# A change to a kernel

A Trainium2 kernel in raw Bass. Each change is traced through the code before it is run; then its result is given, and at the end why.

## The inputs

From the reference program:

~~~python
kernel_name = 'mk_metaformer_d4_conv_nhwc128_r4_2532b5'
~~~

The reference program's inputs, by name, type and shape:

~~~text
x: float32 [1, 128, 128, 32]
L0_conv_ln_in_w: float32 [32]
L0_conv_ln_in_b: float32 [32]
L0_conv_Wga: float32 [32, 32]
L0_conv_bga: float32 [32]
L0_conv_Wla: float32 [32, 32]
L0_conv_bla: float32 [32]
L0_conv_Wgb: float32 [32, 32]
L0_conv_bgb: float32 [32]
L0_conv_Wlb: float32 [32, 32]
L0_conv_blb: float32 [32]
L0_conv_ln_o_w: float32 [32]
L0_conv_ln_o_b: float32 [32]
L0_conv_Wgo: float32 [32, 32]
L0_conv_bgo: float32 [32]
L0_conv_Wlo: float32 [32, 32]
L0_conv_blo: float32 [32]
L0_ffn_gate_w: float32 [16, 32]
L0_ffn_gate_b: float32 [16]
L0_ffn_weight1: float32 [16, 33, 128]
L0_ffn_weight2: float32 [16, 129, 32]
L1_conv_mask: float32 [1, 128, 128]
L1_conv_w_ap: float32 [32, 32]
L1_conv_b_ap: float32 [32]
L1_conv_w_ag: float32 [32, 32]
L1_conv_b_ag: float32 [32]
L1_conv_w_bp: float32 [32, 32]
L1_conv_b_bp: float32 [32]
L1_conv_w_bg: float32 [32, 32]
L1_conv_b_bg: float32 [32]
L1_conv_w_g: float32 [32, 32]
L1_conv_b_g: float32 [32]
L1_conv_w_z: float32 [32, 32]
L1_conv_b_z: float32 [32]
L1_conv_ln_in_w: float32 [32]
L1_conv_ln_in_b: float32 [32]
L1_conv_ln_out_w: float32 [32]
L1_conv_ln_out_b: float32 [32]
L1_ffn_W: float32 [32, 32]
L1_ffn_V: float32 [32, 32]
L1_ffn_gamma: float32 [32]
L1_ffn_beta: float32 [32]
L2_conv_W: float32 [9, 32, 32]
L2_ffn_W: float32 [32, 32]
L2_ffn_V: float32 [32, 32]
L2_ffn_gamma: float32 [32]
L2_ffn_beta: float32 [32]
L3_conv_norm_g: float32 [32]
L3_conv_norm_b: float32 [32]
L3_conv_w1: float32 [32, 64]
L3_conv_b1: float32 [64]
L3_conv_w2: float32 [32, 64]
L3_conv_b2: float32 [64]
L3_conv_wg: float32 [32, 32]
L3_conv_bg: float32 [32]
L3_conv_onorm_g: float32 [32]
L3_conv_onorm_b: float32 [32]
L3_conv_wo: float32 [32, 32]
L3_conv_bo: float32 [32]
L3_ffn_router_w: float32 [32, 8]
L3_ffn_router_b: float32 [8]
L3_ffn_expert_w: float32 [8, 32, 32]
L3_ffn_expert_b: float32 [8, 32]
~~~

## The kernel

This version passes the check below. Parts that the changes do not touch are left out, as marked.

~~~python
from contextlib import ExitStack
import concourse.bass as bass
from concourse import mybir
from concourse.alu_op_type import AluOpType as ALU
F32 = mybir.dt.float32
I32 = mybir.dt.int32
BF16 = mybir.dt.bfloat16
ACT = mybir.ActivationFunctionType
AX = mybir.AxisListType
N = 128
C = 32
G, S = 4, 32
NC = N * C
GC = G * C
BANK = 512
Q = 8
LAG = 2
LOADS = 4
SQ = S // Q
E0, K0, H0 = 16, 8, 128
SEG = N // E0
SEGI = N // SEG
SEGT = SEGI * N
E3 = 8
SLOTS = 4
HALF_ROWS = G * C // 2
TAPS = 9
CHUNK = 16
WARM = 12
ROUNDS = ((CHUNK - WARM, WARM, 0), (0, CHUNK, WARM))
STEPS = WARM + CHUNK
STREAMS = 2
NCH = NC // CHUNK
NS = NCH // STREAMS
NCH_N = N // CHUNK
NS_N = NCH_N // STREAMS
STREAM_ORDER = ((0, 1), (1, 0))
ROWCH = N // CHUNK
ROWS_S = ROWCH // STREAMS
GENERAL_ROUNDS = G * NCH - 1
GENERAL_SCANS = ROWCH - 1
EPS, EPS_C = 1e-5, 1e-6
# ... lines 43 to 49 stand in the diff
FIXED_TOL = 2.0 ** -22
SCAN_TOL = 2.0 * FIXED_TOL
PAR = {}
_at = 0
for _name, _count in (
    [(f"{l}_w", 160) for l in ("L0", "L1", "L3")] + [(f"{l}_wo", 32) for l in ("L0", "L1", "L3")]
    + [(f"{l}_{v}", 1) for l in ("L0", "L1", "L3") for v in ("lnw", "lnb", "low", "lob")]
    + [("gate", E0), ("gate_b", 1), ("conv", TAPS * C)]
    + [(f"{l}_{v}", n) for l in ("R1", "R2") for v, n in (("W", C), ("VT", C), ("gamma", 1), ("beta", 1))]
    + [("router", E3), ("expert", E3 * C)]
):
    PAR[_name] = (_at, _count)
    _at += _count
NPAR = _at
ROW = {}
_at = 0
for _name, _count in ([(f"{l}_b", 160) for l in ("L0", "L1", "L3")] + [(f"{l}_bo", 32) for l in ("L0", "L1", "L3")]
                      + [("router_b", E3), ("expert_b", E3 * C)]):
    ROW[_name] = (_at, _count)
    _at += _count
NROW = _at
class Stage:
    def __init__(self, name, src, dst, scratch, eps, e2):
        self.name, self.s, self.at = name, {}, {}
        self.src, self.dst, self.scratch = src, dst, scratch
        self.eps, self.e2 = eps, e2
        self.ready = None
        self.function = None
        self.banks_free = []
        self.outputs_of = None
        self.wbank = self.wcol = 0
def build(nc, x_d, par_d, row_d, mask_d, w1_d, w2_d, w2l_d, out_d):
    with ExitStack() as ctx:
        def sb(name, shape, dt=F32):
            return ctx.enter_context(nc.sbuf_tensor(name, shape, dt))
        def sem(name):
            return ctx.enter_context(nc.semaphore(name))
        XR = sb("x_rows", [N, NC])
        XC = sb("x_cols", [N, NC])
        Z = sb("z", [N, NC])
        SQR = sb("squares", [N, NC])
        ZT = sb("z_t", [GC, S, N])
        AB = sb("ab", [N, 2 * NC])
        BT = ZT
        GATE = sb("gate", [N, NC])
        SIG = sb("sig", [N, SLOTS, 2 * GC])
        TMP = sb("tmp", [N, 2, 2 * BANK])
        par = sb("par", [GC, NPAR])
        row = sb("row", [1, NROW])
        mask = sb("mask", [N, N])
        stats = sb("stats", [N, 4, N])
        moments = sb("moments", [N, Q, SQ * G, 3])
        ident = sb("ident", [N, N])
        d32 = sb("d32", [N, C])
        d16 = sb("d16", [N, E0])
        e16 = sb("e16", [E0, SEG, E0])
        m4 = sb("m4", [N, G])
        m2 = sb("m2", [N, 2])
        m8 = sb("m8", [N, SEG])
        cent = sb("cent", [GC, GC])
        same32 = sb("same32", [N, G, C])
        same16 = sb("same16", [N, SEG, E0])
        shift = sb("shift", [N, N])
        eps = sb("eps", [N, 4])
        onesf = sb("onesf", [1, N])
        warm_out = sb("warm_out", [1, 32])
        wp = {l: sb(f"wp_{l}", [GC, 2, 5 * C]) for l in TRIS}
        wo = {l: sb(f"wo_{l}", [GC, 2, GC]) for l in TRIS}
        bo = {l: sb(f"bo_{l}", [N, C]) for l in TRIS}
        scaled = {l: sb(f"scaled_{l}", [GC, 5 * C]) for l in TRIS}
        wotmp = {l: sb(f"wotmp_{l}", [GC, GC + C]) for l in TRIS}
        lnb_at = {l: sb(f"lnb_at_{l}", [C, GC]) for l in TRIS}
        last = sb("last", [C, G, C])
        fold = sb("fold", [GC, GC])
        gw = sb("gw", [GC, 2, N])
        PSUM = ctx.enter_context(nc.psum_tensor("psum", [N, 8 * BANK], F32))
        def bank(b, cols=BANK, n=1):
            return PSUM[:, b * BANK:b * BANK + (n - 1) * BANK + cols]
        def blocks(t):
            return t[:, 0:NC].rearrange("p (g s c) -> p g s c", g=G, s=S)
        def pcol(name, rows=GC):
            a, n = PAR[name]
            return par[0:rows, a:a + n]
        def prow(name):
            a, n = ROW[name]
            return row[0:1, a:a + n]
# ... lines 136 to 141 stand in the diff
        const_dve = sem("const_dve")
        const_act = sem("const_act")
        X_LOADED = [[(x_in[q * LOADS // Q], 16 * G)] for q in range(Q)]
        families = {
            "norm": "moments:8 std:8 rstd:8 centred:8 z:8",
            "turn": "zt_ps:8 zt:8",
            "weights": "w_half:4 w_dve:4 w_pe:1",
            "ones": "one:8",
            "tri": "zt_ps:8 zt:8 proj:32 sig:32 gate:32 lin:32 k_ps:8 k_act:4 k_dve:4 kt_ps:8 kt:8"
                   " o_ps:8 o_sq:8 o_sum:8 o_std:8 o_rstd:8 o_rg:8 o_mul:8 xg:8 xb:8 done:8",
            "turn_x": "ps:8 act:4 dve:4",
            "rec": "w_half:2 w_dve:1 w_pe:1 wx_ps:8 wx:8 bn:4 bnc:2 bn_ps:3 std1:1 bnw:5 step_ps:56 step_y0:29 step_y1:29 edge_ps:2"
                   " edge:3 chk:4 chk_ps:1 flag:2 y_ps:8 done:8",
        }
        shared = {}
        def stage(name, kinds, own="", src=None, dst=None, scratch=None, eps=0, e2=0.0):
            L = Stage(name, src, dst, scratch, eps, e2)
            for kind in kinds.split():
                if kind not in shared:
                    shared[kind] = [0, {}]
                    for word in families[kind].split():
                        shared[kind][1][word.split(":")[0]] = sem(f"{kind}_{word.split(':')[0]}")
                before, sems = shared[kind]
                shared[kind][0] += 1
                for word in families[kind].split():
                    key, n = word.split(":")
                    L.s[key], L.at[key] = sems[key], before * int(n)
            for key in own.split():
                L.s[key], L.at[key] = sem(f"{name}_{key}"), 0
            return L
        def wait_all(eng, levels):
            for s, v in levels:
                eng.wait_ge(s, v)
        t0 = stage("L0", "norm weights ones tri", "bt_ps bt_act bt_dve", src=XC, scratch=XR, eps=0, e2=EPS)
        f0 = stage("F0", "norm turn", "w_dve lg_ps lg_act pad best top neg cand_ps cand fin mk_ps mk sel exp esum tot_ps tot w wt_ps"
                   " wt_act wt_dve pool_ps pl plt_ps plt h_ps h o_ps outm_ps outm y_ps done", src=XC, eps=1, e2=0.0)
        t1 = stage("L1", "norm weights ones tri", src=XC, scratch=XR, eps=0, e2=EPS)
        r1 = stage("R1", "norm turn rec", "g_ps g_y0 g_y1 g_edge_ps g_edge g_turned", src=XC, eps=1, e2=0.0)
        v1 = stage("V1", "turn_x", src=XC, dst=XR)
        sc = stage("SC", "norm turn", "pads w_dve w_pool conv row0 row1 kept size chk chk_ps flag g_conv g_row0 g_row1 g_turned"
                   " y_ps done", src=XR, eps=2, e2=0.0)
        v2 = stage("V2", "turn_x", src=XR, dst=XC)
        r2 = stage("R2", "norm turn rec", "g_ps g_y0 g_y1 g_edge_ps g_edge g_turned", src=XC, eps=1, e2=0.0)
        t3 = stage("L3", "norm weights ones tri", src=XC, scratch=XR, eps=0, e2=EPS)
        f3 = stage("F3", "norm ones turn", "w_dve w_pe rank hot rt_ps top diff sg e_ps e_mul e_half e_last e_quart e_sum done", src=XC, eps=1, e2=0.0)
        x_done = lambda L: [(L.s["done"], L.at["done"] + S // 4)]
        x_chunks = lambda L: [[(L.s["done"], L.at["done"] + q + 1)] for q in range(Q)]
        turned = lambda L: [(L.s["act"], L.at["act"] + 4), (L.s["dve"], L.at["dve"] + 4)]
        t0.ready = X_LOADED
        f0.ready = x_chunks(t0)
        t1.ready = [[(f0.s["done"], min(2 * (q % 4) + 2 + SEGI * (q // 4), SEGI // 2))] for q in range(Q)]
        r1.ready = x_chunks(t1)
        v1.ready = x_done(r1)
        sc.ready = [turned(v1)] * Q
        v2.ready = x_done(sc)
        r2.ready = [turned(v2)] * Q
        t3.ready = x_chunks(r2)
        f3.ready = x_chunks(t3)
        for L in (t0, t1, t3, f3):
            L.function = ACT.Sigmoid
        f0.function = ACT.Exp
        f0.outputs_of, r1.outputs_of = t0, t1
        t3.banks_free = x_done(r2)
        f3.early_banks_free = [(t3.s["o_mul"], t3.at["o_mul"] + S // 4 - 2)]
        f3.banks_free = [(t3.s["o_mul"], t3.at["o_mul"] + S // 4)]
        def ln_parts():
            return [stats[:, k, :].rearrange("p (q s g) -> p q s g", q=Q, g=G) for k in (0, 3)]
# ... lines 209 to 214 left out
        LN_STEPS = Q + LAG
        def last_channel(L):
            return C - 1 if "one" in L.s else C
        def ln_dve_step(dve, L, u):
            X4 = by_block(L.src) if L is sc else blocks(L.src).rearrange("p g s c -> p s g c")
            Z4 = by_block(Z)
            STD, RSTD = ln_parts()
            q, before = u, u - 1
            if 0 <= q < Q:
                wait_all(dve, L.ready[q])
                for s in range(SQ):
                    for g in range(0, G, 2):
                        k = s * G + g
                        m = dve.bn_stats(moments[:, q, k:k + 2, :].rearrange("p k m -> p (k m)"),
                                         X4[:, SQ * q + s, g:g + 2, :].rearrange("p g c -> p c g"))
                m.then_inc(L.s["moments"], 1)
            if 0 <= before < Q:
                r, c = slice(SQ * before, SQ * u), last_channel(L)
                dve.wait_ge(L.s["std"], L.at["std"] + before + 1)
                dve.reciprocal(RSTD[:, before], STD[:, before]).then_inc(L.s["rstd"], 1)
                dve.wait_ge(L.s["moments"], L.at["moments"] + before + 1)
                dve.tensor_tensor(Z4[:, r, :, 0:c], X4[:, r, :, 0:c],
                                  ln_moment(before, 1).unsqueeze(3).to_broadcast([N, SQ, G, c]), ALU.subtract)\
                    .then_inc(L.s["centred"], 1)
        def ln_act_step(act, L, u):
            STD, _ = ln_parts()
            q = u
            if 0 <= q < Q:
# ... lines 243 to 245 left out
                if q == Q - 1 and L.function is not None:
                    warm_table(act, L.function)
            q = u - LAG
            if 0 <= q < Q:
                act.wait_ge(L.s["zt_ps"], L.at["zt_ps"] + q + 1)
                dst = ZT[:, 4 * q:4 * q + 4, :]
                if L is sc:
                    dst = RIN[:, :, 4 * q:4 * q + 4].rearrange("p i n -> p n i")
                if L is r1 or L is r2:
                    dst = ZTIME[:, :, 4 * q:4 * q + 4].rearrange("p n s -> p s n")
                act.activation(dst, bank(q % 2).rearrange("p (s n) -> p s n", s=4), ACT.Copy).then_inc(L.s["zt"], 1)
        def ln_pool_step(pool, L, u):
            q = u - 1
            if 0 <= q < Q:
# ... lines 260 to 267 left out
        def ln_dve(dve, L):
            for u in range(LN_STEPS):
                ln_dve_step(dve, L, u)
        def ln_act(act, L):
            warm_table(act, ACT.Sqrt)
            act.wait_ge(const_pool, POOL_CONSTS)
            for u in range(LN_STEPS):
                ln_act_step(act, L, u)
        def ln_pool(pool, L):
            for u in range(LN_STEPS):
# ... lines 278 to 285 left out
        def turn_pe(pe, L, b, src, ps="zt_ps", act="zt_act", dve="zt_dve"):
# ... lines 287 to 291 left out
        def turn_copy(eng, L, b, dst, done, ps="zt_ps"):
# ... lines 293 to 298 left out
        def wait_output_read(pe, L, b):
            T = L.outputs_of
            if T is not None and b % 2 == 0 and b < 6:
# ... lines 302 to 348 left out
            dve.tensor_scalar(fold[:, :].rearrange("p (g c) -> p g c", g=G), m4[:, :].unsqueeze(2).to_broadcast(g_c),
                              d32[:, C - 1:C], -1.0, ALU.mult, ALU.mult).then_inc(const_dve, 1)
            dve.wait_ge(const_dve, 10)
            dve.tensor_tensor(fold[:, :], fold[:, :], ident[:, :], ALU.add).then_inc(const_dve, 1)
            dve.tensor_tensor(m2[:, :], m4[:, 0:2], m4[:, 2:4], ALU.add).then_inc(const_dve, 1)
        def fold_biases(pe, out, w, b, lnb_at=None, w0=None):
            pe.matmul(out, fold[:, :], w, start=True, stop=False)
            if lnb_at is not None:
                pe.matmul(out, lnb_at, w0, start=False, stop=False)
            return pe.matmul(out, last[0:1, :, :], b, start=False, stop=True)
        def by_groups(w, k):
            shape = [GC, k, G, C]
            return w.rearrange("p (k c) -> p k c", k=k).unsqueeze(2).to_broadcast(shape), \
                m4[:, :].unsqueeze(1).unsqueeze(3).to_broadcast(shape)
        TRI_W = 4
        def tri_weights1_dve(dve, L):
            l, sm = L.name, L.s["w_half"]
            dve.tensor_scalar(scaled[l][:, :], pcol(f"{l}_w"), pcol(f"{l}_lnw"), None, ALU.mult).then_inc(sm, 1)
            dve.tensor_scalar(wotmp[l][:, GC:], pcol(f"{l}_wo"), pcol(f"{l}_low"), None, ALU.mult).then_inc(sm, 1)
            dve.tensor_scalar(lnb_at[l][:, :], last[:, :, :].rearrange("p g c -> p (g c)"), pcol(f"{l}_lnb", C), None,
                              ALU.mult).then_inc(sm, 1)
            dve.wait_ge(sm, L.at["w_half"] + 2)
            dve.tensor_tensor(wotmp[l][:, 0:GC].rearrange("p (g c) -> p g c", g=G),
                              wotmp[l][:, GC:].unsqueeze(1).to_broadcast([GC, G, C]),
                              m4[:, :].unsqueeze(2).to_broadcast([GC, G, C]), ALU.mult).then_inc(sm, 1)
        def tri_weights2_dve(dve, L):
            l, sm = L.name, L.s["w_dve"]
            dve.wait_ge(L.s["w_pe"], L.at["w_pe"] + 1)
            dve.wait_ge(const_dve, DVE_CONSTS)
            dve.tensor_tensor(wp[l][:, :, :], bank(L.wbank)[:, 0:5 * C].unsqueeze(1).to_broadcast([GC, 2, 5 * C]),
                              m2[:, :].unsqueeze(2).to_broadcast([GC, 2, 5 * C]), ALU.mult).then_inc(sm, 1)
            dve.tensor_copy(bo[l][:, :], bank(L.wbank)[:, 160:192]).then_inc(sm, 1)
            dve.tensor_copy(wo[l][:, 0, :], bank(L.wbank)[:, 192:320]).then_inc(sm, 1)
            dve.tensor_copy(wo[l][:, 1, :], cent[:, :]).then_inc(sm, 1)
        def tri_weights_pe(pe, L):
            l = L.name
            pe.wait_ge(const_dve, DVE_CONSTS)
            pe.wait_ge(L.s["w_half"], L.at["w_half"] + TRI_W)
            pe.matmul(bank(L.wbank)[:, 160:192], pcol(f"{l}_lob", C).to_broadcast([C, N]), pcol(f"{l}_wo", C),
                      start=True, stop=False)
            pe.matmul(bank(L.wbank)[:, 160:192], onesf[:, :], prow(f"{l}_bo"), start=False, stop=True)
            pe.matmul(bank(L.wbank)[:, 192:320], cent[:, :], wotmp[l][:, 0:GC], start=True, stop=True)
            fold_biases(pe, bank(L.wbank)[:, 0:5 * C], scaled[l][:, :], prow(f"{l}_b"), lnb_at[l][:, :], pcol(f"{l}_w", C))\
                .then_inc(L.s["w_pe"], 1)
        TRI_LN = 5
        KB = [2, 3, 4, 5]
        def slot_bank(s):
            return 2 * ((s + 1) % SLOTS)
        def slot(s):
            o = slot_bank(s) * BANK
            return PSUM[:, o:o + 2 * BANK].rearrange("p (h f) -> p h f", h=2)[:, :, 0:2 * 5 * C]\
                .rearrange("p h (g w) -> p h g w", g=2)
        def tri_pe(pe, L):
            l = L.name
            def project(s):
                pe.wait_ge(L.s["zt"], L.at["zt"] + (s // 4 + 1 if s < SLOTS - 1 else S // 4))
                if s >= SLOTS:
                    pe.wait_ge(L.s["lin"], L.at["lin"] + s - SLOTS + 1)
                for h in range(2):
                    rows = slice(h * HALF_ROWS, (h + 1) * HALF_ROWS)
# ... lines 409 to 417 stand in the diff
                if ahead <= b < ahead + SLOTS - 1:
                    project(b - ahead)
            for s in range(SLOTS - 1, S):
                project(s)
            pe.wait_ge(L.s["lin"], L.at["lin"] + S)
            pe.wait_ge(L.s["zt"], L.at["zt"] + S // 4)
            lhs, rhs = ABt[:, 1], ABt[:, 0]
            if L is t0:
                lhs, rhs = BT, ABt[:, 0]
                for b in range(C // 4):
                    turn_pe(pe, L, b, lambda c: ABt[:, 1, c, :], "bt_ps", "bt_act", "bt_dve")
            for b in range(C // 4):
                if L is t0:
                    pe.wait_ge(L.s["bt_dve" if b % 2 else "bt_act"], L.at["bt_dve" if b % 2 else "bt_act"] + b // 2 + 1)
                if b >= 4:
                    pe.wait_ge(L.s["k_dve" if b % 2 else "k_act"], L.at["k_dve" if b % 2 else "k_act"] + b // 2 - 1)
                for k in range(4):
                    c = 4 * b + k
                    m = pe.matmul(bank(KB[b % 4])[:, k * N:(k + 1) * N], lhs[:, c, :], rhs[:, c, :],
                                  start=True, stop=True)
                m.then_inc(L.s["k_ps"], 1)
            def out_project(b):
                pe.wait_ge(L.s["kt"], L.at["kt"] + b + 1)
                if b >= 3:
                    pe.wait_ge(L.s["o_mul"], L.at["o_mul"] + b - 2)
                for k in range(4):
                    for h in range(2):
                        rows = slice(h * HALF_ROWS, (h + 1) * HALF_ROWS)
                        m = pe.matmul(o_bank(b)[:, h, k, :, :], ZT[rows, 4 * b + k, :], wo[l][rows, :, rows],
                                      start=True, stop=True)
                m.then_inc(L.s["o_ps"], 1)
            pe.wait_ge(L.s["k_act"], L.at["k_act"] + 4)
            pe.wait_ge(L.s["k_dve"], L.at["k_dve"] + 4)
            for b in range(S // 4):
                if b >= 2:
                    pe.wait_ge(L.s["kt"], L.at["kt"] + b - 1)
                for k in range(4):
                    m = pe.transpose(bank(b % 2)[:, k * N:(k + 1) * N], block_of(Z)(4 * b + k), ident[:, :])
                m.then_inc(L.s["kt_ps"], 1)
                if b >= 1:
                    out_project(b - 1)
            out_project(S // 4 - 1)
        def o_bank(b):
            o = (2 + 2 * (b % 3)) * BANK
            return PSUM[:, o:o + 2 * BANK].rearrange("p (h s w f) -> p h s w f", h=2, s=4, w=2)
        def k_copy(eng, L, b):
            eng.wait_ge(L.s["k_ps"], L.at["k_ps"] + b + 1)
            out = Z[:, :].rearrange("p (s g c) -> p c g s", g=G, c=C)[:, 4 * b:4 * b + 4]
            src = bank(KB[b % 4]).rearrange("p (c g s) -> p c g s", c=4, g=G)
            if b % 2:
                eng.tensor_copy(out, src).then_inc(L.s["k_dve"], 1)
            else:
                eng.activation(out, src, ACT.Copy).then_inc(L.s["k_act"], 1)
        def tri_act(act, L, after):
            for s in range(S):
                act.wait_ge(L.s["proj"], L.at["proj"] + s + 1)
                act.activation(GATE[:, s * GC:(s + 1) * GC].rearrange("p (h g c) -> p h g c", h=2, g=2),
                               slot(s)[:, :, :, 4 * C:], ACT.Sigmoid).then_inc(L.s["gate"], 1)
                if s >= SLOTS:
                    act.wait_ge(L.s["lin"], L.at["lin"] + s - SLOTS + 1)
                act.activation(SIG[:, s % SLOTS, :].rearrange("p (h g w) -> p h g w", h=2, g=2),
                               slot(s)[:, :, :, 0:2 * C], ACT.Sigmoid).then_inc(L.s["sig"], 1)
            if L is t0:
# ... lines 481 to 493 left out
            for t in range(TRI_LN + LN_STEPS if after else S // 4 + 2):
# ... lines 495 to 524 left out
        def tri_dve(dve, L, after, between={}):
            for s in range(S):
# ... lines 527 to 530 left out
                if L is t1:
# ... lines 532 to 535 left out
            if L is t0:
# ... lines 537 to 556 left out
            for t in range(TRI_LN + LN_STEPS if after else S // 4 + 4):
# ... lines 558 to 563 left out
                if after:
                    ln_dve_step(dve, after, t - TRI_LN)
        def tri_pool(pool, L, after):
# ... lines 567 to 573 left out
            for t in range(TRI_LN + LN_STEPS if after else S // 4 + 4):
# ... lines 575 to 629 left out
        def f0_pe(pe):
# ... lines 631 to 642 left out
            tri_weights_pe(pe, t1)
# ... lines 644 to 723 left out
        def f0_dve(dve):
# ... lines 725 to 794 left out
            for b in range(SEGI // 2):
# ... lines 796 to 801 left out
                if b % 2:
                    ln_dve_step(dve, t1, b // 2)
            for u in range(SEGI // 4, LN_STEPS):
                ln_dve_step(dve, t1, u)
# ... lines 806 to 816 left out
        for L in (r1, r2):
# ... lines 818 to 935 left out
        def rec_pool(pool, L):
            pool.wait_ge(L.s["z"], L.at["z"] + Q)
# ... lines 938 to 944 left out
        def rec_dve(dve, L, after):
# ... lines 946 to 953 left out
            dve.tensor_tensor(mv[:, 2:3], mv[:, 0:1], bank(6, 1), ALU.subtract).then_inc(L.s["bn"], 1)
            dve.wait_ge(L.s["bn"], L.at["bn"] + 2)
            dve.tensor_tensor(mv[:, 3:4], mv[:, 2:3], mv[:, 2:3], ALU.mult).then_inc(L.s["bn"], 1)
            dve.wait_ge(L.s["bn"], L.at["bn"] + 3)
            dve.tensor_tensor(mv[:, 4:5], mv[:, 3:4], mv[:, 1:2], ALU.add).then_inc(L.s["bn"], 1)
            dve.wait_ge(L.s["bn_ps"], L.at["bn_ps"] + 2)
            dve.tensor_copy(mv[:, 5:6], bank(7, 1)).then_inc(L.s["bnc"], 1)
            dve.wait_ge(L.s["std1"], L.at["std1"] + 1)
            dve.reciprocal(mv[:, 7:8], mv[:, 6:7]).then_inc(L.s["bnw"], 1)
            dve.wait_ge(L.s["bnw"], L.at["bnw"] + 1)
            dve.tensor_tensor(mv[:, 8:9], mv[:, 7:8], pcol(f"{L.name}_gamma"), ALU.mult).then_inc(L.s["bnw"], 1)
            dve.wait_ge(L.s["bnw"], L.at["bnw"] + 2)
            dve.tensor_tensor(mv[:, 11:12], bank(6, 1), mv[:, 8:9], ALU.mult).then_inc(L.s["bnc"], 1)
            dve.wait_ge(L.s["bnc"], L.at["bnc"] + 2)
            dve.tensor_tensor(mv[:, 9:10], pcol(f"{L.name}_beta"), mv[:, 11:12], ALU.subtract).then_inc(L.s["bnw"], 1)
            dve.tensor_scalar(W["wbn"][:, :], W["wbd"][:, :], mv[:, 8:9], None, ALU.mult).then_inc(L.s["bnw"], 1)
            dve.wait_ge(L.s["bn_ps"], L.at["bn_ps"] + 3)
            dve.tensor_copy(W["wbnt"][:, :], bank(6, GC)).then_inc(L.s["bnw"], 1)
            dve.wait_ge(L.s["edge_ps"], L.at["edge_ps"] + 1)
            dve.tensor_copy(Y[:, 0, 0:1], bank(4, 1)).then_inc(L.s["edge"], 1)
            dve.tensor_copy(Y[:, 0, 1:], Y[:, N, 0:S - 1]).then_inc(L.s["edge"], 1)
            dve.tensor_copy(old[:, :, :], inner).then_inc(L.s["edge"], 1)
            for h in range(STREAMS):
                dve.wait_ge(L.s[f"step_y{h}"], L.at[f"step_y{h}"] + STEPS + 1)
            dve.wait_ge(L.s["edge"], L.at["edge"] + 3)
            dve.tensor_tensor(moved[:, 1:, :], inner, old[:, :, :], ALU.subtract).then_inc(L.s["chk"], 1)
            dve.tensor_tensor(moved[:, 0, 1:], Y[:, N, 0:S - 1], Y[:, 0, 1:], ALU.subtract).then_inc(L.s["chk"], 1)
            dve.wait_ge(L.s["edge_ps"], L.at["edge_ps"] + 2)
            dve.tensor_tensor(moved[:, 0, 0:1], bank(0, 1), Y[:, 0, 0:1], ALU.subtract).then_inc(L.s["chk"], 1)
            dve.wait_ge(L.s["chk"], L.at["chk"] + 3)
            dve.tensor_reduce(mv[:, 10:11], moved[:, :, :].rearrange("p b s -> p (b s)"), AX.X, ALU.max,
                              apply_absolute_value=True).then_inc(L.s["chk"], 1)
            set_flag(dve, L, bank(1)[0:1, 0:GC], FIXED_TOL)
            for h in range(STREAMS):
                dve.engine_nop().then_inc(L.s[f"g_y{h}"], 1)
            dve.wait_ge(L.s["flag"], L.at["flag"] + 2)
            differs = dve.value_load(flag_i[0:1, 0:1], min_val=0, max_val=1)
            with dve.If(differs != 0):
                with dve.Fori(0, GENERAL_ROUNDS) as r:
                    dve.wait_ge(L.s["g_edge_ps"], L.at["g_edge_ps"] + r + 1)
                    dve.tensor_copy(Y[:, 0, 0:1], bank(4, 1)).then_inc(L.s["g_edge"], 1)
                    dve.tensor_copy(Y[:, 0, 1:], Y[:, N, 0:S - 1]).then_inc(L.s["g_edge"], 1)
                dve.wait_ge(L.s["g_turned"], L.at["g_turned"] + 1)
            X4 = blocks(XC)
            for b in range(1 + LN_STEPS if after else S // 4):
                if b < S // 4:
                    dve.wait_ge(L.s["y_ps"], L.at["y_ps"] + b + 1)
                    x = X4[:, :, 4 * b:4 * b + 4, :].rearrange("p g s c -> p s g c")
                    dve.tensor_tensor(x, x, bank(4 + b % 4).rearrange("p (s g c) -> p s g c", s=4, g=G), ALU.add)\
                        .then_inc(L.s["done"], 1)
                if after:
                    ln_dve_step(dve, after, b - 1)
        NB = N // G
        ROWB = NB + 2
        RIN = GATE[:, :].rearrange("p (i n) -> p i n", i=N)
        SCN = AB[:, 0:(N + 1) * ROWB].rearrange("p (i n) -> p i n", n=ROWB)
        ends = SCN[:, 0:N:CHUNK, 1:1 + NB]
        kept = TMP[:, 0, 0:ROWCH * NB].rearrange("p (k n) -> p k n", n=NB)
        differ = TMP[:, 1, 0:ROWCH * NB]
        toep = sb("toep", [GC, 3, G, C])
# ... lines 1014 to 1020 stand in the diff
                    for mo in range(G):
                        tap = TAPS // 2 + G * (b - 1) + m - mo
                        if 0 <= tap < TAPS:
                            pool.tensor_copy(toep[m * C:(m + 1) * C, b, mo, :],
                                             par[m * C:(m + 1) * C, a + tap * C:a + (tap + 1) * C])\
                                .then_inc(sc.s["w_pool"], 1)
            pool.wait_ge(sc.s["w_pool"], SCAN_COPIES)
        def scan_rows(t, off, h):
            return t[:, bass.ds(off + h * ROWS_S * CHUNK, ROWS_S, CHUNK), :]
        def scan_pool(pool):
            L = sc
            pool.wait_ge(L.s["z"], L.at["z"] + Q)
            pool.memset(SCN[:, 0, :], 0.0).then_inc(L.s["pads"], 1)
            pool.memset(SCN[:, 1:, 0:ROWB:ROWB - 1], 0.0).then_inc(L.s["pads"], 1)
            pool.wait_ge(L.s["zt"], L.at["zt"] + NB // 4)
            for h in range(STREAMS):
                pool.tensor_copy(scan_rows(SCN[:, :, 1:1 + NB], CHUNK - WARM, h), scan_rows(RIN, CHUNK - WARM - 1, h))\
                    .then_inc(L.s[f"row{h}"], 1)
        def scan_pe(pe):
            L = sc
            turn_all_z_pe(pe, L)
            pe.wait_ge(L.s["pads"], L.at["pads"] + 2)
            pe.wait_ge(L.s["w_pool"], L.at["w_pool"] + SCAN_COPIES)
            def turn_rows(b):
                for n in range(4 * b, 4 * b + 4):
                    m = pe.transpose(bank(4 + b % 4)[:, n % 4 * N:(n % 4 + 1) * N], SCN[:, 1:, 1 + n], ident[:, :])
                return m
            def step(off, h):
                for b in range(3):
                    m = pe.matmul(bank(2 + h, ROWS_S * NB), toep[:, b, :, :], scan_rows(SCN[:, :, b:b + NB], off, h),
                                  start=(b == 0), stop=(b == 2))
                return m
            for r, (first, steps, before) in enumerate(ROUNDS):
                if r >= 1:
                    for h in range(STREAMS):
                        pe.wait_ge(L.s[f"row{h}"], L.at[f"row{h}"] + before + 1)
                    pe.wait_ge(L.s["kept"], L.at["kept"] + 1)
                for k in range(steps):
                    for h in range(STREAMS):
                        pe.wait_ge(L.s[f"row{h}"], L.at[f"row{h}"] + before + k + 1)
                        step(first + k, h).then_inc(L.s["conv"], 1)
            for h in range(STREAMS):
                pe.wait_ge(L.s[f"row{h}"], L.at[f"row{h}"] + STEPS + 1)
            turn_rows(0).then_inc(L.s["y_ps"], 1)
            turn_rows(1).then_inc(L.s["y_ps"], 1)
            pe.wait_ge(L.s["size"], L.at["size"] + 2)
            pe.matmul(bank(1)[0:1, 0:GC], mv[:, 11:12], ident[:, :], start=True, stop=False)
            pe.wait_ge(L.s["chk"], L.at["chk"] + 2)
            pe.matmul(bank(1)[0:1, 0:GC], mv[:, 10:11], ident[:, :], start=False, stop=True).then_inc(L.s["chk_ps"], 1)
            turn_rows(2).then_inc(L.s["y_ps"], 1)
            turn_rows(3).then_inc(L.s["y_ps"], 1)
            pe.wait_ge(L.s["flag"], L.at["flag"] + 2)
            differs = pe.value_load(flag_i[0:1, 0:1], min_val=0, max_val=1)
            with pe.If(differs != 0):
                with pe.Fori(0, GENERAL_SCANS) as r:
                    with pe.Fori(0, CHUNK // 2) as pair:
                        for k in range(2):
                            for h in range(STREAMS):
                                if k == h == 0:
                                    pe.wait_ge(L.s["g_row1"], r * CHUNK + (L.at["g_row1"] + 1))
# ... lines 1081 to 1090 left out
        def scan_dve(dve):
# ... lines 1092 to 1098 left out
            for h in range(STREAMS):
                dve.wait_ge(L.s[f"row{h}"], L.at[f"row{h}"] + 1)
            for r, (first, steps, before) in enumerate(ROUNDS):
# ... lines 1102 to 1106 left out
                for k in range(steps):
                    for h in range(STREAMS):
                        dve.wait_ge(L.s["conv"], L.at["conv"] + 2 * (before + k) + h + 1)
                        row_step(first + k, h).then_inc(L.s[f"row{h}"], 1)
# ... lines 1111 to 1171 left out
        def f3_weights_pe(pe):
            a, b = PAR["router"][0], ROW["router_b"][0]
            fold_biases(pe, bank(f3.wbank)[:, 0:F3_COLS], par[:, a:a + F3_COLS], row[0:1, b:b + F3_COLS])\
                .then_inc(f3.s["w_pe"], 1)
        def f3_pe(pe):
# ... lines 1177 to 1192 left out
            wait_all(pe, L.banks_free)
# ... lines 1194 to 1261 left out
            dve.wait_ge(L.s["hot"], L.at["hot"] + 1)
            then(dve.tensor_tensor(RT[4], RT[5], RT[3], ALU.add))
            wts = RT[4].rearrange("p (s g) e -> p s e g", g=G)
            def weigh(s):
                dve.wait_ge(L.s["e_ps"], L.at["e_ps"] + s + 1)
                if s >= 4:
                    dve.wait_ge(L.s["e_half"], L.at["e_half"] + s - 3)
                dve.tensor_tensor(WEIGHED[:, s % 4, :].rearrange("p (e g c) -> p e g c", e=E3, g=G), f3_out(s),
                                  wts[:, s].unsqueeze(3).to_broadcast([N, E3, G, C]), ALU.mult).then_inc(L.s["e_mul"], 1)
            def add_pair(j):
                dve.wait_ge(L.s["e_sum"], L.at["e_sum"] + j + 1)
                dve.tensor_tensor(pair_x(j), pair_x(j), bank(6 + j % 2, 2 * GC).rearrange("p (s g c) -> p s g c", s=2, g=G),
                                  ALU.add).then_inc(L.s["done"], 1)
            for j in range(EPAIRS):
                weigh(2 * j)
                weigh(2 * j + 1)
                if j >= SUM_LAG:
                    add_pair(j - SUM_LAG)
            dve.wait_ge(L.s["e_mul"], L.at["e_mul"] + S)
            half_sum(dve, S - 1, "e_last")
            dve.wait_ge(L.s["e_last"], L.at["e_last"] + 1)
            quarter_sum(dve, EPAIRS - 1, "e_last")
            for j in range(EPAIRS - SUM_LAG, EPAIRS):
                add_pair(j)
        def pair_x(j):
            return blocks(XC)[:, :, 2 * j:2 * j + 2, :].rearrange("p g s c -> p s g c")
        def half_sum(eng, s, done="e_half"):
            halves = WEIGHED[:, s % 4, :].rearrange("p (a e f) -> p a e f", a=2, f=GC)
            eng.tensor_tensor(HALVES[:, s // 2 % 4, :, s % 2, :], halves[:, 0], halves[:, 1], ALU.add)\
                .then_inc(f3.s[done], 1)
        def quarter_sum(eng, j, done="e_quart"):
            halves = HALVES[:, j % 4, :, 1, :]
            eng.tensor_tensor(halves[:, 0:2], halves[:, 0:2], halves[:, 2:4], ALU.add).then_inc(f3.s[done], 1)
        def f3_pool(pool):
            L = f3
            pool.wait_ge(L.s["sg"], L.at["sg"] + 1)
            pool.tensor_tensor(RT[5], RT[1], W1S.unsqueeze(2).to_broadcast([N, N, E3]), ALU.mult).then_inc(L.s["hot"], 1)
            for s in range(S - 1):
                pool.wait_ge(L.s["e_mul"], L.at["e_mul"] + s + 1)
                if s >= 8:
                    pool.wait_ge(L.s["e_sum"], L.at["e_sum"] + s // 2 - 3)
                half_sum(pool, s)
                if s % 2:
                    pool.wait_ge(L.s["e_half"], L.at["e_half"] + s + 1)
                    quarter_sum(pool, s // 2)
        for L, b, col in ((t0, 2, 0), (t1, 0, 0), (t3, 1, 0), (f3, 4, 0), (r1, 5, 0), (r2, 5, GC)):
            L.wbank, L.wcol = b, col
        def later_weights_pe(pe):
            tri_weights_pe(pe, t3)
            f3_weights_pe(pe)
            rec_weights_pe(pe, r1)
            rec_weights_pe(pe, r2)
        def later_weights_dve(dve):
            tri_weights2_dve(dve, t1)
            tri_weights2_dve(dve, t3)
            f3_weights_dve(dve)
            rec_weights2_dve(dve, r1)
            rec_weights2_dve(dve, r2)
        block = ctx.enter_context(nc.Block())
        @block.sync
# ... lines 1322 to 1330 stand in the diff
            sp.dma_start(mask[:, :], mask_d).then_inc(par_in, 16)
            sp.dma_start(w1[:, :, :], w1_d).then_inc(par_in, 16)
            sp.dma_start(w2[:, :, :], w2_d).then_inc(par_in, 16)
            sp.dma_start(w2l[:, :], w2l_d).then_inc(par_in, 16)
            out4 = out_d.rearrange("(g s) j c -> j g s c", g=G)
            for b in range(S // 4):
                sp.wait_ge(f3.s["done"], f3.at["done"] + 2 * b + 2)
                for g in range(G):
                    sp.dma_start(out4[:, g, 4 * b:4 * b + 4, :], XC4[:, g, 4 * b:4 * b + 4, :]).then_inc(out_stored, 16)
            sp.wait_ge(out_stored, 16 * G * (S // 4))
        @block.gpsimd
        def _(pool):
            consts_pool(pool)
            f3_weights_pool(pool)
            ln_pool(pool, t0)
            scan_weights_pool(pool)
            tri_pool(pool, t0, f0)
            f0_pool(pool)
            ln_pool(pool, t1)
            tri_pool(pool, t1, r1)
            rec_pool(pool, r1)
            ln_pool(pool, sc)
            scan_pool(pool)
            ln_pool(pool, r2)
            rec_pool(pool, r2)
            ln_pool(pool, t3)
            tri_pool(pool, t3, f3)
# ... lines 1358 to 1363 stand in the diff
            ln_act(act, t1)
            tri_act(act, t1, r1)
            rec_act(act, r1)
            turn_x_copy(act, v1, 0)
            ln_act(act, sc)
            turn_x_copy(act, v2, 0)
            ln_act(act, r2)
            rec_act(act, r2)
            ln_act(act, t3)
            tri_act(act, t3, f3)
            f3_act(act)
# ... lines 1375 to 1387 stand in the diff
            f0_dve(dve)
            tri_dve(dve, t1, r1)
            rec_dve(dve, r1, None)
            turn_x_copy(dve, v1, 1)
            ln_dve(dve, sc)
            scan_dve(dve)
            turn_x_copy(dve, v2, 1)
            ln_dve(dve, r2)
            rec_dve(dve, r2, t3)
            tri_dve(dve, t3, f3)
# ... lines 1398 to 1405 stand in the diff
            rec_pe(pe, r1)
            turn_x_pe(pe, v1)
            scan_pe(pe)
            turn_x_pe(pe, v2)
            rec_pe(pe, r2)
            tri_pe(pe, t3)
            f3_pe(pe)
def packed(inputs, np):
    def col(a, rows=N):
        a = np.asarray(a).reshape(-1, 1)
        return np.tile(a, (rows // a.shape[0], 1))
    def mat(a):
        return np.tile(np.asarray(a), (G, 1))
    L0, L1, L3, F0, F3 = "L0_conv_", "L1_conv_", "L3_conv_", "L0_ffn_", "L3_ffn_"
    i = inputs
    parts = [mat(np.concatenate([i[L0 + n] for n in ("Wga", "Wgb", "Wla", "Wlb", "Wgo")], 1)),
             mat(np.concatenate([i[L1 + n] for n in ("w_ag", "w_bg", "w_ap", "w_bp", "w_g")], 1)),
             mat(np.concatenate([i[L3 + n] for n in ("w2", "w1", "wg")], 1)),
             mat(i[L0 + "Wlo"]), mat(i[L1 + "w_z"]), mat(i[L3 + "wo"])]
    for p, names in ((L0, ("ln_in_w", "ln_in_b", "ln_o_w", "ln_o_b")), (L1, ("ln_in_w", "ln_in_b", "ln_out_w", "ln_out_b")),
                     (L3, ("norm_g", "norm_b", "onorm_g", "onorm_b"))):
        parts += [col(i[p + n]) for n in names]
    parts += [mat(np.asarray(i[F0 + "gate_w"]).T), col(i[F0 + "gate_b"]),
              mat(np.asarray(i["L2_conv_W"]).transpose(1, 0, 2).reshape(C, TAPS * C))]
    for p in ("L1_ffn_", "L2_ffn_"):
        parts += [mat(i[p + "W"]), mat(np.asarray(i[p + "V"]).T), col(i[p + "gamma"]), col(i[p + "beta"])]
    parts += [mat(i[F3 + "router_w"]), mat(np.asarray(i[F3 + "expert_w"]).transpose(1, 0, 2).reshape(C, E3 * C))]
    par = np.concatenate(parts, 1)
    rows = [i[L0 + n] for n in ("bga", "bgb", "bla", "blb", "bgo")]
    rows += [i[L1 + n] for n in ("b_ag", "b_bg", "b_ap", "b_bp", "b_g")]
    rows += [i[L3 + n] for n in ("b2", "b1", "bg")] + [i[L0 + "blo"], i[L1 + "b_z"], i[L3 + "bo"]]
    rows += [i[F3 + "router_b"], np.asarray(i[F3 + "expert_b"]).reshape(-1)]
    row = np.concatenate([np.asarray(r) for r in rows])[None, :]
    return {
        "x": np.asarray(i["x"]).reshape(N, N, C),
        "par": par,
        "row": row,
        "mask": np.asarray(i[L1 + "mask"])[0].T,
        "w1": np.asarray(i[F0 + "weight1"]).transpose(1, 0, 2),
        "w2": np.asarray(i[F0 + "weight2"])[:, 0:H0].transpose(1, 0, 2),
        "w2l": np.asarray(i[F0 + "weight2"])[:, H0].T,
    }
def kernel(**inputs):
    import numpy as _np
    import concourse.bacc as _bacc
    from concourse.bass_utils import run_bass_kernel_spmd as _run
    nc = _bacc.Bacc("TRN2", target_bir_lowering=False, num_devices=1)
    arrays, args = {}, []
    for name, a in packed(inputs, _np).items():
        a = _np.ascontiguousarray(a)
        arrays[f"in_{name}_dram"] = a
        args.append(nc.dram_tensor(f"in_{name}_dram", a.shape, mybir.dt.from_np(a.dtype), kind="ExternalInput").ap())
    out = nc.dram_tensor("out_0_dram", (N, N, C), F32, kind="ExternalOutput").ap()
    build(nc, *args, out)
    r = _run(nc, [arrays], core_ids=[0])
    return r.results[0]["out_0_dram"].reshape(1, N, N, C)
~~~

## The check

Each version is built for the chip and then run in the instruction-level simulator with its race detector on. The run must end, and the outputs must be finite and agree with the reference within bounds. A version can fail by a data race, a semaphore race, a deadlock, NaN or inf, wrong values, a read of memory that it has not written, or a refusal by the build. The simulator fills memory that was never written with NaN and refuses most reads of bytes that still belong to an earlier tile.

## Change 1, to the kernel above

~~~diff
--- before.py
+++ after.py
@@ -43,7 +43,8 @@
 TRIS = ("L0", "L1", "L3")
 POOL_CONSTS = 11
 DVE_CONSTS = 12
-PAR_FIRST = 16 * 2
+PAR_FIRST = 16 * 3
+PAR_REST = 16 * 2
 PAR_LOADS = 16 * 4
 SCAN_COPIES = 36
 FAR = 1.0e30
@@ -136,6 +137,7 @@
         ABt = AB[:, :].rearrange("p (a c n) -> p a c n", a=2, c=C)
         x_in = [sem(f"x_in{q}") for q in range(LOADS)]
         par_first = sem("par_first")
+        par_rest = sem("par_rest")
         par_in = sem("par_in")
         out_stored = sem("out_stored")
         const_pool = sem("const_pool")
@@ -409,9 +411,12 @@
                     m = pe.matmul(bank(slot_bank(s) + h, 2 * 5 * C), ZT[rows, s, :], wp[l][rows, :, :],
                                   start=True, stop=True)
                 m.then_inc(L.s["proj"], 1)
-            ahead = 4 if L.banks_free else 2
+            ahead = 5 if L is t0 else 4 if L.banks_free else 2
             for b in range(S // 4):
                 turn_z_pe(pe, L, b)
+                if L is t0 and b == 1:
+                    pe.wait_ge(par_first, PAR_FIRST)
+                    tri_weights_pe(pe, t0)
                 if b == ahead:
                     pe.wait_ge(L.s["w_dve"], L.at["w_dve"] + TRI_W)
                     wait_all(pe, L.banks_free)
@@ -1014,7 +1019,7 @@
         def scan_weights_pool(pool):
             pool.memset(toep[:, :, :, :], 0.0).then_inc(sc.s["w_dve"], 1)
             pool.wait_ge(sc.s["w_dve"], sc.at["w_dve"] + 1)
-            pool.wait_ge(par_first, PAR_FIRST)
+            pool.wait_ge(par_rest, PAR_REST)
             a = PAR["conv"][0]
             for m in range(G):
                 for b in range(3):
@@ -1322,9 +1327,6 @@
         def _(sp):
             XC4, D4 = blocks(XC), x_d.rearrange("(g s) j c -> j g s c", g=G)
             for q in range(LOADS):
-                if q == 1:
-                    sp.dma_start(par[:, :], par_d).then_inc(par_first, 16)
-                    sp.dma_start(row[:, :], row_d).then_inc(par_first, 16)
                 r = slice(q * S // LOADS, (q + 1) * S // LOADS)
                 for g in range(G):
                     sp.dma_start(XC4[:, g, r, :], D4[:, g, r, :]).then_inc(x_in[q], 16)
@@ -1358,6 +1360,13 @@
             f3_pool(pool)
         @block.scalar
         def _(act):
+            a, b = PAR["L1_w"][0], PAR["L0_wo"][0]
+            c = PAR["conv"][0]
+            act.dma_start(par[:, 0:a], par_d[:, 0:a]).then_inc(par_first, 16)
+            act.dma_start(par[:, b:c], par_d[:, b:c]).then_inc(par_first, 16)
+            act.dma_start(row[:, :], row_d).then_inc(par_first, 16)
+            act.dma_start(par[:, a:b], par_d[:, a:b]).then_inc(par_rest, 16)
+            act.dma_start(par[:, c:], par_d[:, c:]).then_inc(par_rest, 16)
             ln_act(act, t0)
             tri_act(act, t0, f0)
             f0_act(act)
@@ -1375,13 +1384,14 @@
         @block.vector
         def _(dve):
             consts_dve(dve)
-            ln_dve_step(dve, t0, 0)
-            dve.wait_ge(par_first, PAR_FIRST)
-            tri_weights1_dve(dve, t0)
-            for u in range(1, LN_STEPS):
+            for u in range(LN_STEPS):
                 ln_dve_step(dve, t0, u)
-                if u == 1:
+                if u == 2:
+                    dve.wait_ge(par_first, PAR_FIRST)
+                    tri_weights1_dve(dve, t0)
+                if u == 6:
                     tri_weights2_dve(dve, t0)
+            dve.wait_ge(par_rest, PAR_REST)
             tri_dve(dve, t0, f0, {
                 4: lambda dve: tri_weights1_dve(dve, t1), 8: lambda dve: tri_weights1_dve(dve, t3), 12: lambda dve: rec_weights1_dve(dve, r1),
                 16: lambda dve: rec_weights1_dve(dve, r2), 20: f0_weights_dve})
@@ -1398,8 +1408,6 @@
             f3_dve(dve)
         @block.tensor
         def _(pe):
-            pe.wait_ge(par_first, PAR_FIRST)
-            tri_weights_pe(pe, t0)
             tri_pe(pe, t0)
             f0_pe(pe)
             tri_pe(pe, t1)
~~~

### Trace

**Step 1. The hunks in order.**
- Constants: `PAR_FIRST` goes from 32 to 48, and `PAR_REST` = 32 is new.
- A new semaphore, `par_rest`.
- `tri_pe`: `ahead` becomes 5 for t0. `tri_weights_pe(pe, t0)` now runs inside the turn loop at b == 1, using bank 2 (`wbank` of t0) beside the turn banks.
- `scan_weights_pool` waits on `par_rest`.
- The SP queue loses the loads of `par` and `row`.
- The ACT queue gains five loads: three increment `par_first`, two increment `par_rest`.
- DVE: `tri_weights1_dve(t0)` moves behind LN step 2, `tri_weights2_dve(t0)` behind step 6, and a `par_rest` wait precedes `tri_dve`.
- PE: the leading `par_first` wait and weights call are removed.

**Step 2. Do the five loads cover `par` exactly?** Offsets follow from the `PAR` list. L0_w is 0..160, L1_w 160..320, L3_w 320..480, L0_wo starts at 480, L1_wo at 512, L3_wo at 544. The twelve single columns are 576..588, gate is 588..604, gate_b is 604, conv starts at 605. So a = 160, b = 480, c = 605. The slices are 0:160, 480:605, 160:480 and 605:end, with no gap and no overlap. SBUF and DRAM slices have equal shapes, 128 rows each. The Trainium skill's DMA page lists ACT as a legal HWDGE issuer for plain copies, and neither a cast nor a transpose is involved.

**Step 3. Are the counts complete totals?** `par_first` gets 3 × 16 = 48, the value of `PAR_FIRST`. `par_rest` gets 2 × 16 = 32, the value of `PAR_REST`. The same page warns that a partial count of DMAs sharing a semaphore proves nothing; both waits ask for the full sum, so no partial count can satisfy them. SP's remaining DMAs use `x_in`, `par_in` and `out_stored`, none of whose totals move.

**Step 4. Does t0's weight work read only the first group?** `tri_weights1_dve` reads L0_w (0..160), L0_lnw, L0_wo, L0_low and L0_lnb (480..588). `tri_weights_pe` reads L0_lob, L0_wo, L0_w and `row`. All of them lie in the three `par_first` loads. DVE runs `dve.wait_ge(par_first, PAR_FIRST)` before its calls, and PE has the same wait at b == 1. Covered on both engines.

**Step 5. Who reads the second group?** On DVE, `tri_weights1_dve` for t1 and t3, `rec_weights1_dve` and `f0_weights_dve` run inside `tri_dve(dve, t0, ...)`, behind `dve.wait_ge(par_rest, PAR_REST)`. On Pool, the conv taps are at 605 onward and the wait before the copies is now `par_rest`. On PE, `tri_weights_pe(pe, t1)` reads L1_w at 160..320 with no direct `par_rest` wait. It first runs `pe.wait_ge(L.s["w_half"], L.at["w_half"] + TRI_W)`, whose increments come from DVE instructions issued after DVE's `par_rest` wait. That chain orders the DMA before PE. `f3_weights_pe` reads the router and expert columns after `tri_weights_pe(pe, t3)`, behind the same kind of chain. The bodies of `f3_weights_pool` and the F0 readers are left out; no `w_pool` semaphore appears in F3's list, and nothing printed shows a parameter read there.

**Step 6. The removed PE head: did it protect anything else?** `tri_weights_pe` holds `pe.wait_ge(const_dve, DVE_CONSTS)`, which used to precede every transpose. Now `turn_z_pe` for b = 0 and 1 comes first and reads `ident`. Its wait lines are left out, but the transpose consumes Z. Z's chain is: DVE `reciprocal` and `centred`, then Pool's z, then PE. DVE's `consts_dve` precedes step 0, and there `dve.tensor_tensor(fold[:, :], fold[:, :], ident[:, :], ALU.add)` reads `ident` behind `dve.wait_ge(const_dve, 10)`. DVE has therefore already ordered itself after the write of `ident`, whichever engine wrote it, if that read is itself race-free. Later DVE increments pass the order to Pool and PE. On PE, the remaining constants (`cent`, `fold`, `last`, `onesf`) are read only after the wait on `DVE_CONSTS` inside the moved call.

**Step 7. Deadlock by hand, first trips.** DVE u = 0 makes moments 1. u = 1 makes moments 2 and needs std 1 from ACT u = 0. u = 2 makes moments 3, needs std 2 from ACT u = 1, and issues rstd and centred for q = 1. Pool can finish z for q = 0 and 1. Then DVE waits on `par_first`, whose DMAs ACT issued before anything else, and raises `w_half` to 4. ACT u = 2 needs `zt_ps` 1, which PE supplies at b = 0. PE at b = 1 needs z 2, then `par_first`, then `w_half` 4. Nothing there depends on a later PE trip.

**Step 8. Deadlock, middle and last trips.** DVE u = 6 needs std for q = 5, which ACT writes first in its u = 5. Before that ACT finished u = 4 with zt for q = 2, needing `zt_ps` 3, from PE b = 2. PE at b = 2 is past the weight matmuls and not yet at `ahead`. DVE then enters `tri_weights2_dve` and waits on `w_pe` 1, issued at PE b = 1. PE at b = 5 turns q = 5, whose rstd and centred DVE issued in u = 6 before its weights, and then waits on `w_dve` 4. DVE never needs `zt_ps` 6 in between. `LN_STEPS` is 8 + 2 = 10, so u = 6 is reached. After that u = 7 needs std for q = 6, made at the start of ACT u = 6, before ACT's zt for q = 4; no cycle forms. Had the weights copy been placed behind an ACT step needing PE b = 6, it would block; it is not.

**Step 9. Projection slots.** With `ahead` 5, b = 5, 6, 7 call `project(0)`, `project(1)`, `project(2)`. The later loop starts at `SLOTS - 1` = 3, so none is skipped or repeated. `slot_bank` gives banks 2, 4, 6 and then 0. Slots 0 to 2 avoid banks 0 and 1, where turns continue; slot 3 waits for all eight `zt`.

**Step 10. Bank 2.** The weight matmuls write bank 2 while ACT reads banks 0 and 1. DVE reads bank 2 behind `w_pe` 1. `project(0)` overwrites bank 2 behind `w_dve` 4, which counts all four DVE instructions, the bank's readers included. Each accumulation group in bank 2 closes before the next opens, in an unchanged order, so a later start flag spoils nothing.

**Step 11. Other t0 and t1 effects.** For t1 and t3 the `L is t0` tests are false and `ahead` stays as before. Pool's `par_rest` wait sits behind `ln_pool(pool, t0)` and depends only on ACT's opening DMAs, so it delays and cannot block.

**Step 12. Weighing.** No fault was met. The riskiest new access is the transposes' early read of `ident`, closed by DVE's `fold` addition that reads `ident` ahead of every rstd that PE depends on; next is PE's read of L1_w, closed by its `w_half` wait. The unseen bodies of `turn_z_pe` and `f3_weights_pool` leave a small doubt. The forecast is that the version runs to the end with correct values.

Verdict before the run: it passes the check (chance of passing: 90 in 100).

### Result

The version passed the check. It also gave the right result on a Trainium2 chip.

## Why change 1 passed

A near version deadlocked:

~~~text
DeadlockException: Deadlock detected!
simulate(): machine quiescent with 24 timeline(s) still parked — deadlock:
  core 0 I-165: parked on SemWait { wait: SyncWait { sync_type: semaphore, id: 114, ant_name: Some("norm_centred"), wait_mode: sem_ge_imm, wait_value: Some(7), wait_reg: None }, receive_overhead_ns: 35 }
  core 0 I-2126: parked on SemWait { wait: SyncWait { sync_type: semaphore, id: 112, ant_name: Some("norm_std"), wait_mode: sem_ge_imm, wait_value: Some(7), wait_reg: None }, receive_overhead_ns: 7 }
[cut]
~~~

From that version to this one:

~~~diff
--- before.py
+++ after.py
@@ -412,7 +412,10 @@
                                   start=True, stop=True)
                 m.then_inc(L.s["proj"], 1)
-            ahead = 4 if L.banks_free else 2
+            ahead = 5 if L is t0 else 4 if L.banks_free else 2
             for b in range(S // 4):
                 turn_z_pe(pe, L, b)
+                if L is t0 and b == 1:
+                    pe.wait_ge(par_first, PAR_FIRST)
+                    tri_weights_pe(pe, t0)
                 if b == ahead:
                     pe.wait_ge(L.s["w_dve"], L.at["w_dve"] + TRI_W)
@@ -1387,5 +1390,5 @@
                     dve.wait_ge(par_first, PAR_FIRST)
                     tri_weights1_dve(dve, t0)
-                if u == Q - 1:
+                if u == 6:
                     tri_weights2_dve(dve, t0)
             dve.wait_ge(par_rest, PAR_REST)
@@ -1406,6 +1409,4 @@
         @block.tensor
         def _(pe):
-            pe.wait_ge(par_first, PAR_FIRST)
-            tri_weights_pe(pe, t0)
             tri_pe(pe, t0)
             f0_pe(pe)
~~~

The place most likely to break is the wait cycle between PE, ACT and DVE around `tri_weights2_dve(dve, t0)`. PE stops at `if b == ahead:` for `w_dve`. ACT's zt copy of block q waits on `zt_ps` q + 1, and ACT cannot start the next std until that copy has issued. These rules come from the code.

In the near version t0's `ahead` was 2, so PE parked with `zt_ps` at 3. ACT at u = 5 made std 6, then needed `zt_ps` 4, which PE gives only at b = 3. DVE copied the weights only after step 7, and step 7 waits for std 7, which ACT makes at u = 6. The message shows exactly that wait, for `norm_std` to reach 7; the wait for `norm_centred` to reach 7 is likely Pool's, behind DVE's same step. PE's own park is not in the printed part of the message; it follows from the code.

Now `if u == 6:` puts the copy behind step 6, which needs only std 6, already made before ACT's zt wait. `ahead = 5 if L is t0` also lets PE reach `zt_ps` 6 before it waits, enough for ACT's u = 7 and std 8. By the printed waits either line alone would break that cycle (each alone: not run). The weights at b == 1 need only DVE through step 2, so they add no cycle.

The trace in hindsight. The forecast was right. Step 8 decided it: DVE's copy follows step 6, ACT makes std 6 before its zt wait, and PE waits for `w_dve` only after b = 5. Step 7 closes the other new wait, PE at b == 1. 

Step 12 ranked the early read of `ident` as riskiest, while the near run broke on the wait cycle that step 8 had already closed.

Steps 5 and 6 rested partly on left-out lines: the bodies of `f3_weights_pool`, `turn_z_pe` and `ln_pool_step`. The simulator's pass reports no race on those reads in that run; the correct chip run is separate evidence of the result.

To carry over. When a weight copy is moved into a pipelined loop across engines, trace each engine's program order at the block where the consumer parks. Check that the copy's preceding step needs no value which a third engine makes only after a block the parked engine has not yet issued.
